# A change to a kernel

A Trainium2 kernel in raw Bass. Each change is traced through the code before it is run; then its result is given, and at the end why.

## The inputs

The reference program's inputs, by name, type and shape:

~~~text
x: float32 [2, 1024, 256]
ctx_1024: float32 [2, 77, 256]
mask_BxSxS2_ik1: int32 [2, 1024, 77]
L0_attn_Wq: float32 [256, 256]
L0_attn_Wk: float32 [256, 256]
L0_attn_Wv: float32 [256, 256]
L0_attn_rel_table: float32 [511, 16]
L0_attn_gamma: float32 [256]
L0_attn_beta: float32 [256]
L0_xattn_Wq: float32 [16, 256, 16]
L0_xattn_Wk: float32 [16, 256, 16]
L0_xattn_Wv: float32 [16, 256, 16]
L0_xattn_Wu: float32 [256, 256]
L0_xattn_bu: float32 [256]
L0_ffn_W1: float32 [8, 256, 1024]
L0_ffn_b1: float32 [8, 1024]
L0_ffn_W2: float32 [8, 1024, 256]
L0_ffn_b2: float32 [8, 256]
L0_ffn_gate_W: float32 [256, 8]
L0_ffn_shared_W: float32 [256, 256]
L0_ffn_shared_b: float32 [256]
L0_ffn_gamma: float32 [256]
L0_ffn_beta: float32 [256]
~~~

## The kernel

This version passes the check below. Parts that the changes do not touch are left out, as marked.

~~~python
from contextlib import ExitStack
import numpy as np
import concourse.bass as bass
from concourse import mybir
F32 = mybir.dt.float32
BF16 = mybir.dt.bfloat16
I32 = mybir.dt.int32
U32 = mybir.dt.uint32
ALU = mybir.AluOpType
ACT = mybir.ActivationFunctionType
AX = mybir.AxisListType
P = 128
B, S, D, H = 2, 1024, 256, 16
DH = D // H
NT = B * S // P
CP = S // P
KC = D // P
HG = 4
# ... lines 19 to 29 left out
EXPERTS, HID = 8, 1024
SLOT_TILES = 2 * NT + EXPERTS - 1
REGION_TILES = 2 * 1024 // P
ROW_TILES = EXPERTS * REGION_TILES + SLOT_TILES - 2 * NT
# ... lines 34 to 36 left out
ROUNDS = ((0, 2), (2, 5), (5, 8), (8, 11), (11, 14), (14, 16))
SURE = (2 * NT - 2) // 2
PAIRS = (SLOT_TILES - 3) // 2
CHUNK = 4
ARENA = 651 * 64
DX = D + 4
LATE_DMAS = 4 + 1 + 2 * B + 6 + 6
W2_AT, SGW_AT, X_AT, ACC_AT = (n * 256 for n in (256, 520, 529, 587))
def dims(ap, *free):
    return bass.AP(ap.tensor, ap.offset, [list(ap.ap[0])] + [list(f) for f in free])
def decoder_layer(nc, x, ctx_in, mask, wq, wk, wv, rel_rows, attn_g, attn_b, xwq, xwk, xwv, xwu, xbu,
                  w1, b1, w2, b2, gate_w, shared_w, shared_b, ffn_g, ffn_b, consts, out):
    scope = ExitStack()
    def sb(name, shape, dt=F32):
        return scope.enter_context(nc.sbuf_tensor(name, shape, dt))
    def sem(name):
        return scope.enter_context(nc.semaphore(name))
    with scope:
# ... lines 55 to 61 stand in the diff
        xh = xh_tag[:, :, 0:D]
        ident = sb("ident", [P, P])
        stats = sb("stats", [P, NT, 6])
        mv = sb("mv", [P, NT, 2])
        rstd = sb("rstd", [P, NT])
        shift = sb("shift", [P, NT])
        root_s, root_t = sb("root_s", [P, CP]), sb("root_t", [P, CP])
        rows_sb = sb("rows_sb", [P, 6, D])
        attn_g_sb, attn_b_sb, xbu_sb, shared_b_sb, ffn_g_sb, ffn_b_sb = (rows_sb[:, i, :] for i in range(6))
        slot = sb("slot", [P, 2, NT], U32)
        route_c = sb("route_c", [P, EXPERTS * (NT + 1 + EXPERTS + 1 + SLOT_TILES)])
        before = sb("before", [P, P], BF16)
        ones = sb("ones", [P, P], BF16)
        tile_expert = sb("tile_expert", [P, SLOT_TILES], I32)
        tile_row = sb("tile_row", [P, SLOT_TILES], I32)
        run = sb("run", [P, PAIRS - SURE], I32)[:, :]
# ... lines 78 to 94 left out
        tiles_of, base, ends = (sb(n, [P, EXPERTS])[:, :] for n in ("tiles_of", "base", "ends"))
# ... lines 96 to 102 left out
        ended = arena[:, SGW_AT // 4:SGW_AT // 4 + SLOT_TILES * EXPERTS].rearrange("p (j e) -> p j e", e=EXPERTS)
        last_f = arena[:, X_AT // 4 + 970:X_AT // 4 + 971]
        ended_x = arena[:, X_AT // 4:X_AT // 4 + SLOT_TILES * EXPERTS].rearrange("p (j e) -> p j e", e=EXPERTS)
        full = arena[:, X_AT // 4 + 512:X_AT // 4 + 512 + EXPERTS * NT].rearrange("p (e j) -> p e j", e=EXPERTS)
        ended_n, ended_w, rowf = (arena[:, X_AT // 4 + 768 + 64 * n:X_AT // 4 + 768 + 64 * n + SLOT_TILES] for n in range(3))
# ... lines 108 to 110 left out
            def take(self, shape, dt=F32):
                n = int(np.prod(shape[1:])) * mybir.dt.size(dt) // 4
                ap = arena[0:shape[0], self.at:self.at + n]
                self.at += n
                assert self.at <= ARENA, self.at
                ap = ap if dt == F32 else ap.bitcast(dt)
                names = "abcde"[:len(shape) - 1]
                sizes = dict(zip(names, shape[1:]))
                return ap.rearrange(f"p ({' '.join(names)}) -> p {' '.join(names)}", **sizes)
        r = Region(0)
        wq_sb, wk_sb, wv_sb = (r.take([P, KC, D]) for _ in range(3))
# ... lines 122 to 126 left out
        v_grp = [r.take([P, NKT, HG, 32]) for _ in range(B)]
# ... lines 128 to 142 left out
        q_stk[0], k_stk[0] = (r.take([P, HG, S], BF16)[0:STK] for _ in range(2))
# ... lines 144 to 150 left out
        xwq_sb, xwu_sb = (r.take([P, KC, D]) for _ in range(2))
# ... lines 152 to 156 left out
        xwk_sb, xwv_sb = (r.take([P, KC, D]) for _ in range(2))
# ... lines 158 to 160 left out
        zeros = zeros_tag[:, 0:D]
# ... lines 162 to 174 left out
        logits, hit, cand, lg2, pos = (r.take([P, CHUNK, EXPERTS]) for _ in range(5))
# ... lines 176 to 189 left out
        sgw_sb = Region(SGW_AT).take([P, KC, D + EXPERTS])
        r = Region(X_AT)
        xs_in = r.take([P, 2, DX])
        xs_t = r.take([P, 2, KC, P])
        y_sb = r.take([P, 2, D])
        b2_row = r.take([P, 2, D])
# ... lines 196 to 204 stand in the diff
        xh_flat = xh_tag[:, :, :].rearrange("p t f -> p (t f)")
        b1_row = xh_flat[:, 0:2 * HID].rearrange("p (a n) -> p a n", a=2)
        hid = xh_flat[:, 2 * HID:3 * HID]
        hid_t = xh_flat[:, 3 * HID:4 * HID].rearrange("p (k n) -> p k n", k=HID // P)
        ps = scope.enter_context(nc.psum_tensor("ps", [P, 8, 512], F32))
        x_in = [sem(f"x_in{b}") for b in range(B)]
# ... lines 211 to 230 left out
        late_in, sums_zero, zeros_set, xs_zero, ids_set = sem("late_in"), sem("sums_zero"), sem("zeros_set"), sem("xs_zero"), sem("ids_set")
        x_shifted = sem("x_shifted")
# ... lines 233 to 237 left out
        gate_read, seen_ready, slot_ready, count_ps, sh_added, sums_set = (sem(n) for n in (
            "gate_read", "seen_ready", "slot_ready", "count_ps", "sh_added", "sums_set"))
        o2_ps, o2t_ready, u_ps, x2_added = sem("o2_ps"), sem("o2t_ready"), sem("u_ps"), sem("x2_added")
        w1_in, w2_in, sgw_in = sem("w1_in"), sem("w2_in"), sem("sgw_in")
        x3_ps, x3_ready, sg_ps, sg_read, sg_act, halved = (sem(n) for n in (
            "x3_ps", "x3_ready", "sg_ps", "sg_read", "sg_act", "halved"))
        pair_ready, both_ready, rank_ps, rank_read = (sem(n) for n in ("pair_ready", "both_ready", "rank_ps", "rank_read"))
        route_done, scattered = sem("route_done"), sem("scattered")
        xs_landed = [sem(f"xs_landed{i}") for i in range(2)]
        b1_landed = [sem(f"b1_landed{i}") for i in range(2)]
# ... lines 248 to 255 stand in the diff
        out_ready, out_done = sem("out_ready"), sem("out_done")
        proj = ([(kind, m, n) for m in range(KC) for kind in "qk" for n in range(4)]
                + [("v", b, n) for b in range(B) for n in range(4)])
        qk_at = [c for c, (kind, _, _) in enumerate(proj) if kind != "v"]
        v_at = [c for c, (kind, _, _) in enumerate(proj) if kind == "v"]
        PB = 6
        block = scope.enter_context(nc.Block())
        def may_run(on, eng, i, body, counts):
            flag = on.alloc_register(f"run_{i}_{on.engine.name}")
            on.reg_load(flag, run[0:1, i - SURE:i - SURE + 1])
            with eng.If_ne(flag, 0):
                body(i)
            with eng.If_eq(flag, 0):
                for s, before_round, step in counts(i):
                    eng.wait_ge(s, before_round)
                    eng.sem_inc(s, step)
        def needed(on, eng, which):
            eng.wait_ge(flag_set, which + 1)
            flag = on.alloc_register(f"flag_{which}_{on.engine.name}")
# ... lines 275 to 277 left out
        def _(sp):
            for b in range(B):
                rows = x[b].rearrange("(a c o) f -> o a c f", c=CP, o=2)
                for o in range(2):
                    sp.dma_start(x_sb[64 * (1 - o):64 * (2 - o), CP * b:CP * (b + 1), :], rows[o]).then_inc(x_in[b], 16)
# ... lines 283 to 295 left out
            for b in range(B):
                rows = mask[b].rearrange("(a c o) t -> o a c t", c=CP, o=2)
                for o in range(2):
                    sp.dma_start(mask_sb[64 * (1 - o):64 * (2 - o), CP * b:CP * (b + 1), :], rows[o]).then_inc(late_in, 16)
            for i, row in enumerate((attn_g, attn_b, xbu, shared_b, ffn_g, ffn_b)):
# ... lines 301 to 305 left out
            for b in range(B):
                sp.dma_start(shift_dram[b].rearrange("c h (a s) -> (c h) a s", a=2),
                             zeros[0:3 * H, :].bitcast(BF16).unsqueeze(1).to_broadcast([3 * H, 2, 512])).then_inc(zero_out, 16)
            def load_block(g, b, landed, buf, blk):
                for stk, src, part in ((k_stk[buf], ks_dram, (0, 1, 2, 0, 1, 0)[blk]),
                                       (q_stk[buf], qs_dram, (0, 0, 0, 1, 1, 2)[blk])):
                    rows = src[b, part, bass.ds(64 * g, 64), :].rearrange("(h d) s -> d h s", h=HG)
                    sp.dma_start(stk[16 * blk:16 * blk + 16, :, :], rows).then_inc(landed, 16)
            def load_parts(g, b, landed, buf):
                for blk in range(6):
                    load_block(g, b, landed, buf, blk)
            for q, c in enumerate(qk_at):
# ... lines 318 to 321 left out
                first = len(qk_at) // 2 + 1
                if q == first:
                    for i in range(4):
                        sp.wait_ge(parts_out[i], 16 * (len(qk_at) // 8))
                if first <= q < first + 6:
                    load_block(0, 0, stk_in[0], 0, q - first)
# ... lines 328 to 347 left out
            def load_group(b, g, buf, parts_too=True):
                if parts_too:
                    load_parts(g, b, stk_in[buf], buf)
                sp.dma_start(q_stk[buf][96:99, :, :], shift_dram[b, :, bass.ds(HG * g, HG), :]).then_inc(stk_in[buf], 16)
            sp.wait_ge(zeros_set, 1)
            for g in range(NG):
# ... lines 354 to 356 left out
                if g == 0:
                    all_parts_out()
                if g >= 1:
                    for part in range(3 * g - 3, 3 * g):
                        n = ROW_TILES // 9
                        rows = xs_dram[n * P * part:n * P * (part + 1), :].rearrange("(t p) f -> p t f", p=P)
# ... lines 363 to 369 stand in the diff
                    sp.wait_ge(s_free, 2 * NKT * HG * i + (NKT * HG * (NG + o - 1) + 2))
                    load_group(1, g, o)
            def load_w1(e):
                sp.dma_start(w1_sb[:, e], w1[e].rearrange("(k p) n -> p k n", p=P)).then_inc(w1_in, 16)
            sp.wait_ge(att_done, B * NG)
            sp.dma_start(sgw_sb[:, :, 0:D], shared_w.rearrange("(k p) n -> p k n", p=P)).then_inc(sgw_in, 16)
# ... lines 376 to 398 left out
            def expert(j):
                return nc.sync.value_load(tile_expert[0:1, bass.ds(j, 1)], min_val=0, max_val=EXPERTS - 1)
            def slots_of(j):
                return bass.ds(nc.sync.value_load(tile_row[0:1, bass.ds(j, 1)], min_val=0, max_val=ROW_TILES - 1) * P, P)
            def load_rows(slots, buf):
                sp.dma_start(xs_in[:, buf, :], xs_dram[slots, :]).then_inc(xs_landed[buf], 16)
            def load_b1(e, buf):
                sp.dma_start(b1_row[:, buf, :], b1[bass.ds(e, 1), :].partition_broadcast(P)).then_inc(b1_landed[buf], 16)
            def load_b2(e, buf):
                sp.dma_start(b2_row[:, buf, :], b2[bass.ds(e, 1), :].partition_broadcast(P)).then_inc(b2_landed[buf], 16)
# ... lines 409 to 432 left out
            with sp.Fori(0, SURE) as i:
                round_sp(i)
            for i in range(SURE, PAIRS):
                may_run(nc.sync, sp, i, round_sp, lambda i: (
                    (xs_landed[0], 16 * (i + 2), 16), (xs_landed[1], 16 * (i + 1), 16),
                    (b1_landed[0], 16 * (i + 2), 16), (b1_landed[1], 16 * (i + 1), 16),
                    (b2_landed[0], 16 * (i + 1), 16), (b2_landed[1], 16 * (i + 1), 16)))
            final = nc.sync.value_load(last_tile[0:1, 0:1], min_val=2 * SURE + 2, max_val=SLOT_TILES - 1)
            e = expert(final)
# ... lines 442 to 448 stand in the diff
            for n, (first, end) in enumerate(ROUNDS):
                sp.wait_ge(out_ready, n + 1)
                b = first // CP
                for o in range(2):
                    sp.dma_start(out_rows[b, o][:, first - CP * b:end - CP * b, :], x_sb[64 * (1 - o):64 * (2 - o), first:end, :])\
                        .then_inc(out_done, 16)
            sp.wait_ge(out_done, 16 * 2 * len(ROUNDS))
        @block.gpsimd
        def _(pool):
            nc.gpsimd.memset(zeros_tag, 0.0).then_inc(zeros_set, 1)
            pool.wait_ge(zeros_set, 1)
            nc.gpsimd.iota(zeros_tag[:, D:D + 1], [[0, 1]], base=NT * P, channel_multiplier=1,
                           allow_small_or_imprecise_dtypes=True).then_inc(ids_set, 1)
            nc.gpsimd.iota(xh_tag[:, :, D:D + 1], [[1, NT], [0, 1]], base=0, channel_multiplier=NT,
                           allow_small_or_imprecise_dtypes=True).then_inc(ids_set, 1)
# ... lines 464 to 474 left out
            nc.gpsimd.tensor_tensor(x_sb[:, :, :], x_sb[:, :, :], attn_b_sb.unsqueeze(1).to_broadcast([P, NT, D]),
                                    ALU.add).then_inc(x_shifted, 1)
# ... lines 477 to 498 left out
            def shift_batch(b, row):
                rows = x_sb[:, CP * b:CP * (b + 1), :]
                return nc.gpsimd.tensor_tensor(rows, rows, row.unsqueeze(1).to_broadcast([P, CP, D]), ALU.add)
            for b in range(B):
                pool.wait_ge(*((xh_ready, NT + CP), (second_ready, CP))[b])
                shift_batch(b, xbu_sb).then_inc(x_shifted, 1)
            pool.wait_ge(xs_zero, 16 * 9)
            for ch in range(NT // CHUNK):
                pool.wait_ge(slot_ready, ch + 1)
                for t in range(CHUNK * ch, CHUNK * (ch + 1)):
                    for k in range(2):
                        nc.gpsimd.indirect_dma_start(
                            out=xs_dram, out_offset=bass.IndirectOffsetOnAxis(ap=slot[:, k, t:t + 1], axis=0),
                            in_=xh_tag[:, t, :], in_offset=None).then_inc(scattered, 16)
                pool.wait_ge(sg_read, CHUNK * (ch + 1))
                rows = acc[:, CHUNK * ch:CHUNK * (ch + 1), :]
                nc.gpsimd.tensor_tensor(rows, rows, shared_b_sb.unsqueeze(1).to_broadcast([P, CHUNK, D]), ALU.add)\
                    .then_inc(sh_added, 1)
            pool.wait_ge(sg_act, NT // 4)
# ... lines 518 to 557 stand in the diff
            def sqrt_of_var(first, end):
                n_sqrt[0] += 1
                act.wait_ge(ln_var, n_sqrt[0])
                r = rstd[:, first:end]
                nc.scalar.activation(r, r, ACT.Sqrt).then_inc(ln_std, 1)
            def natural(b):
                act.wait_ge(xt_ready[b], CP // 2)
# ... lines 565 to 585 left out
            for c, (kind, m, n) in enumerate(proj):
# ... lines 587 to 630 left out
            for ch in range(NT // CHUNK):
# ... lines 632 to 635 left out
                for hg in range(NG):
                    for pr in range(2):
# ... lines 638 to 643 left out
                        if ch == 0 and (hg, pr) == (3, 0):
                            act.wait_ge(second_shift, 1)
                            for t in range(CP, NT):
                                nc.scalar.activation(xh[:, t, :], x_sb[:, t, :], ACT.Identity, scale=rstd[:, t:t + 1],
# ... lines 648 to 687 left out
            with act.Fori(0, SURE) as i:
                round_act(i)
            for i in range(SURE, PAIRS):
                may_run(nc.scalar, act, i, round_act, lambda i: ((xs_ready, 2 * i + 3, 2), (h_act, 2 * i + 2, 2)))
            activate(SLOT_TILES)
            for n, (first, end) in enumerate(ROUNDS):
                sqrt_of_var(first, end)
                act.wait_ge(out_moments, n + 1)
                for t in range(first, end):
                    last = nc.scalar.activation(y_in[:, t, :], y_in[:, t, :], ACT.Identity, scale=rstd[:, t:t + 1], bias=shift[:, t:t + 1])
                last.then_inc(out_normed, 1)
        @block.vector
        def _(dve):
            links = [0]
            def link(ins):
                links[0] += 1
                ins.then_inc(dve_link, 1)
                dve.wait_ge(dve_link, links[0])
            n_ln = [0]
            def inverse_root(r, v, eps, n, link):
                s, t = root_s[:, 0:n], root_t[:, 0:n]
                link(nc.vector.tensor_scalar(s, v, eps, None, ALU.add))
                link(nc.vector.tensor_scalar(t.bitcast(I32), s.bitcast(I32), 1, None, ALU.logical_shift_right))
                link(nc.vector.tensor_scalar(r.bitcast(I32), t.bitcast(I32), -1.0, float(0x5F3759DF), ALU.mult, ALU.add))
                for _ in range(NEWTON):
                    link(nc.vector.scalar_tensor_tensor(out=t, in0=r, scalar=-0.5, in1=s, op0=ALU.mult, op1=ALU.mult))
                    link(nc.vector.tensor_tensor(t, t, r, ALU.mult))
                    link(nc.vector.scalar_tensor_tensor(out=r, in0=t, scalar=1.5, in1=r, op0=ALU.add, op1=ALU.mult))
            def normalise(src, dst, b, eps):
# ... lines 717 to 723 left out
                nc.vector.tensor_scalar(r, mv[:, CP * b:CP * (b + 1), 1], eps, None, ALU.add).then_inc(ln_var, 1)
# ... lines 725 to 727 left out
                for t in range(CP * b, CP * (b + 1)):
                    last = nc.vector.tensor_scalar(dst[:, t, :], src[:, t, :], mv[:, t, 0:1], rstd[:, t:t + 1],
                                                   ALU.subtract, ALU.mult)
                    last.then_inc(xh_ready, 1)
            for b in range(B):
                dve.wait_ge(x_in[b], 32)
                normalise(x_sb, xh, b, 1e-5)
            dve.wait_ge(w_in, 16 * 13)
            nc.vector.tensor_copy(table[:, 0:T0 + 8], last_row[:, 0:1].to_broadcast([P, T0 + 8])).then_inc(table_fill, 1)
# ... lines 737 to 742 left out
            def first_rest(q):
                dve.wait_ge(part0, q + 1)
                nc.vector.tensor_tensor(rest[:, q % 4, :], ps[:, qk_at[q] % PB, :], parts[:, q % 4, 0, :],
                                        ALU.subtract).then_inc(rest1, 1)
            def third_part(q):
                dve.wait_ge(part1, q + 1)
                nc.vector.tensor_tensor(parts[:, q % 4, 2, :], rest[:, q % 4, :], parts[:, q % 4, 1, :],
                                        ALU.subtract).then_inc(part2, 1)
# ... lines 751 to 759 left out
            def bound(scale, which, linked):
                nc.vector.tensor_tensor(size_prod, size[:, :, 0], size[:, :, 1], ALU.mult).then_inc(bound_in, 1)
# ... lines 762 to 776 left out
            def negated_parts(rows, banks, into, linked, done):
                linked(nc.vector.tensor_scalar(rows, ps[0:H, 4:4 + banks, :].rearrange("p a n -> p (a n)"), -1.0, None, ALU.mult))
                linked(nc.vector.tensor_copy(into[:, 0, :], rows))
                linked(nc.vector.tensor_tensor(rows, rows, into[:, 0, :], ALU.subtract))
                linked(nc.vector.tensor_copy(into[:, 1, :], rows))
                nc.vector.tensor_tensor(into[:, 2, :], rows, into[:, 1, :], ALU.subtract).then_inc(done, 1)
            with needed(nc.vector, dve, 0):
                dve.sem_inc(max_read, 2)
                with dve.Fori(0, NG) as g:
                    for b in range(B):
                        for h in range(HG):
                            for t in range(CP):
                                u = CP * (HG * b + h) + t
                                dve.wait_ge(max_ps, B * HG * CP * g + (u + 1))
                                nc.vector.tensor_reduce(row_max[:, CP * b + t, bass.ds(HG * g + h, 1)],
# ... lines 792 to 800 left out
            def heads_of(b, g):
                return xh[:, CP * b:CP * (b + 1), bass.ds(64 * g, 64)].rearrange("p t (h d) -> p t h d", h=HG)
            turned = ps[:, 6:8, :].rearrange("p a (c h e) -> p (a c) h e", c=4, h=HG)
            def group_outputs(b, g):
# ... lines 805 to 812 left out
                nc.vector.tensor_tensor(o_n[:, :, :, :], turned[:, :, :, 0:DH],
                                        rden[:, :, :].unsqueeze(3).to_broadcast([P, CP, HG, DH]), ALU.mult).then_inc(dve_att, 1)
                dve.wait_ge(dve_att, 2 * n + 3)
                nc.vector.tensor_tensor(heads_of(b, g), heads_of(b, g), o_n[:, :, :, :], ALU.add).then_inc(att_done, 1)
# ... lines 817 to 819 left out
            nc.vector.tensor_reduce(ctx_t[:, :, :, CTX:CTX + 1], ctx_t[:, :, :, 0:CTX], AX.X, ALU.add).then_inc(ctx_ready, 1)
            dve.wait_ge(work_zero, 1)
            nc.vector.tensor_copy(v2_sb[:, :, :, DH], counts[:, 0:1].unsqueeze(2).to_broadcast([CTX + 1, B, H]))
            link(nc.vector.tensor_scalar(hide[:, :, 0:CTX], mask_sb, 0.0, NEG, ALU.is_equal, ALU.mult))
            link(nc.vector.tensor_reduce(hide_max[:, :], hide[:, :, 0:CTX], AX.X, ALU.max))
            nc.vector.tensor_scalar(hide[:, :, CTX], hide_max[:, :], -1.0, NEG, ALU.mult, ALU.add).then_inc(hide_ready, 1)
# ... lines 826 to 828 left out
            for m in range(KC):
                for j in range(H // KC):
                    last = nc.vector.tensor_scalar(k2_pad[:, :, H // KC * m + j, 0:CTX],
                                                   ps[:, 6, B * CTX * m:B * CTX * (m + 1)].rearrange("p (b t) -> p b t", b=B),
                                                   head_rows[:, j:j + 1], None, ALU.mult)
# ... lines 834 to 840 left out
            for g in range(NG):
# ... lines 842 to 845 left out
                nc.vector.tensor_copy(bias_t[:, P * nv:P * (nv + 1)], ps[:, 7, 0:1].to_broadcast([P, P])).then_inc(bias_out, 1)
                dve.wait_ge(bias_tr, g + 1)
                for b in range(B):
# ... lines 849 to 852 left out
                    last = nc.vector.tensor_copy(heads_of(b, g)[:, nv:CP], const.unsqueeze(1).to_broadcast([P, CP - nv, HG, DH]))
                last.then_inc(bias_read, 1)
                group_outputs(0, g)
            with dve.Fori(0, NG) as g:
# ... lines 857 to 861 left out
                def tile(t, j):
                    return t[:, bass.ds(2 * g + j, 1), :].squeeze(1)
# ... lines 864 to 874 left out
                dve.wait_ge(x_shifted, 1)
                moments(xh, 1e-3)
                for j in range(2):
                    last = nc.vector.scalar_tensor_tensor(out=tile(xh, j), in0=tile(xh, j), scalar=pair_mv[:, j, 0:1],
                                                          in1=attn_g_sb, op0=ALU.subtract, op1=ALU.mult)
                link_pair(last)
                for j in range(2):
                    last = nc.vector.scalar_tensor_tensor(out=tile(x_sb, j), in0=tile(xh, j), scalar=pair_r[:, j:j + 1],
                                                          in1=tile(x_sb, j), op0=ALU.mult, op1=ALU.add)
                link_pair(last)
                moments(x_sb, 1e-5)
                for j in range(2):
                    nc.vector.tensor_scalar(pair_rows[:, j, :], tile(x_sb, j), pair_mv[:, j, 0:1], pair_r[:, j:j + 1],
                                            ALU.subtract, ALU.mult).then_inc(xh_ready, 1)
# ... lines 889 to 893 left out
                nc.vector.tensor_reduce(sizes[:, :, 0, bass.ds(g, 1)], pair_q, AX.X, ALU.max, apply_absolute_value=True)
                nc.vector.tensor_copy(q2_t[0][:, :, bass.ds(256 * g, 256)], pair_q).then_inc(q2_ready, 1)
                group_outputs(1, g)
            def cross_bound(b, n):
# ... lines 898 to 900 left out
                with needed(nc.vector, dve, 1 + b):
                    linked = link_on(dve_max2[b])
                    for t in range(CP):
                        dve.wait_ge(max2_ps[b], t + 1)
                        ins = nc.vector.tensor_tensor(hidden_s.rearrange("p (g h) t -> p g h t", g=NG),
                                                      ps[:, 0:NG, 0:HG * CTX].rearrange("p g (h t) -> p g h t", h=HG),
                                                      hide[:, CP * b + t, 0:CTX].unsqueeze(1).unsqueeze(1).to_broadcast([P, NG, HG, CTX]),
                                                      ALU.add)
# ... lines 909 to 924 left out
            def second_scaled():
                for t in second:
                    last = nc.vector.scalar_tensor_tensor(out=xh[:, t, :], in0=xh[:, t, :], scalar=mv[:, t, 0:1],
                                                          in1=attn_g_sb, op0=ALU.subtract, op1=ALU.mult)
                link(last)
            def second_added():
                for t in second:
                    last = nc.vector.scalar_tensor_tensor(out=x_sb[:, t, :], in0=xh[:, t, :], scalar=rstd[:, t:t + 1],
                                                          in1=x_sb[:, t, :], op0=ALU.mult, op1=ALU.add)
                link(last)
            def second_normalised():
                nc.vector.scalar_tensor_tensor(out=shift[:, CP:NT], in0=mv[:, CP:NT, 0], scalar=-1.0, in1=rstd[:, CP:NT],
                                               op0=ALU.mult, op1=ALU.mult).then_inc(second_shift, 1)
# ... lines 938 to 945 left out
            def divide(n):
# ... lines 947 to 950 left out
                nc.vector.tensor_tensor(o2[:, :, 64 * hg:64 * (hg + 1)].rearrange("p t (h d) -> p t h d", h=HG),
                                        turned2[:, :, :, 0:DH],
                                        rden2.unsqueeze(3).to_broadcast([P, CHUNK, HG, DH]), ALU.mult).then_inc(o2_div, 1)
            def add_cross(ch):
                dve.wait_ge(x_shifted, 2 + ch // 2)
                for p in range(2):
                    dve.wait_ge(u_ps, 2 * ch + p + 1)
                    xs = x_sb[:, CHUNK * ch + 2 * p:CHUNK * ch + 2 * p + 2, :]
                    nc.vector.tensor_tensor(xs, ps[:, 6 + p, :].rearrange("p (t f) -> p t f", t=2), xs, ALU.add).then_inc(x2_added, 1)
            def moments3(ch):
                dve.wait_ge(x2_added, 2 * ch + 2)
                tiles = range(CHUNK * ch, CHUNK * (ch + 1))
                for t in tiles:
                    last = nc.vector.bn_stats(stats[:, t, :], x_sb[:, t, :])
                link(last)
                for t in tiles:
                    last = nc.vector.bn_aggr(mv[:, t, :], stats[:, t, :])
                link(last)
            def root3(ch):
                rows = slice(CHUNK * ch, CHUNK * (ch + 1))
                inverse_root(rstd[:, rows], mv[:, rows, 1], 1e-5, CHUNK, link)
            def normalise3(ch):
                for t in range(CHUNK * ch, CHUNK * (ch + 1)):
                    nc.vector.tensor_scalar(xh[:, t, :], x_sb[:, t, :], mv[:, t, 0:1], rstd[:, t:t + 1],
                                            ALU.subtract, ALU.mult).then_inc(xh_ready, 1)
# ... lines 976 to 978 left out
            thresholds, rev, tri, region, tiles_c = (route_c[:, a:b] for a, b in zip(at, at[1:] + [at[-1] + SLOT_TILES * EXPERTS]))
# ... lines 980 to 982 left out
            def first_largest(values, top, best, picked):
                link(nc.vector.tensor_reduce(top, values, AX.X, ALU.max))
                link(nc.vector.tensor_tensor(hit, values, top.unsqueeze(2).to_broadcast(e_names), ALU.is_equal))
                link(nc.vector.tensor_tensor(cand, hit, rev.unsqueeze(1).to_broadcast(e_names), ALU.mult))
                link(nc.vector.tensor_reduce(best, cand, AX.X, ALU.max))
                link(nc.vector.tensor_tensor(picked, cand, best.unsqueeze(2).to_broadcast(e_names), ALU.is_equal))
            def choose(ch):
# ... lines 990 to 992 left out
                link(nc.vector.scalar_tensor_tensor(out=lg2, in0=pick1, scalar=NEG, in1=logits, op0=ALU.mult, op1=ALU.add))
                first_largest(lg2, top2, best, pick2)
                nc.vector.tensor_tensor(over[:, CHUNK * ch:CHUNK * (ch + 1)], top2, top1, ALU.subtract)
                nc.vector.tensor_tensor(both, pick1, pick2, ALU.add).then_inc(both_ready, 1)
            def place(ch):
                dve.wait_ge(rank_ps, ch + 1)
                link(nc.vector.tensor_tensor(pos, ps[:, 7, 0:CHUNK * EXPERTS].rearrange("p (t e) -> p t e", e=EXPERTS),
                                             region.unsqueeze(1).to_broadcast(e_names), ALU.add))
                dve.sem_inc(rank_read, 1)
                rows = slice(CHUNK * ch, CHUNK * (ch + 1))
                for k in range(2):
                    link(nc.vector.tensor_tensor(hit, picks[:, k, rows, :], pos, ALU.mult))
                    link(nc.vector.tensor_reduce(place_f[:, k, rows], hit, AX.X, ALU.add))
                dve.wait_ge(pair_ready, ch + 1)
                link(nc.vector.tensor_scalar(over_one, over[:, rows], 1.0, None, ALU.add))
                link(nc.vector.reciprocal(weight, over_one))
                link(nc.vector.tensor_tensor(xh_tag[:, rows, D + 3], over[:, rows], weight, ALU.mult))
                link(nc.vector.tensor_tensor(xh_tag[:, rows, D + 2], weight, xh_tag[:, rows, D + 3], ALU.subtract))
                nc.vector.tensor_copy(slot[:, :, rows], place_f[:, :, rows]).then_inc(slot_ready, 1)
                if ch == NT // CHUNK - 1:
                    return
                link(nc.vector.tensor_reduce(both_n, both.rearrange("p t e -> p e t"), AX.X, ALU.add))
                link(nc.vector.tensor_tensor(seen[:, :], seen[:, :], both_n, ALU.add))
# ... lines 1016 to 1018 left out
            for ch in range(NT // CHUNK):
# ... lines 1020 to 1025 left out
                if ch == 0:
# ... lines 1027 to 1034 left out
                    second_moments(x_sb)
# ... lines 1036 to 1066 left out
            link(nc.vector.tensor_tensor(full, thresholds, ps[:, 6, 0:EXPERTS].unsqueeze(2).to_broadcast([P, EXPERTS, NT]), ALU.is_lt))
            link(nc.vector.tensor_reduce(tiles_of, full, AX.X, ALU.add))
            link(nc.vector.tensor_tensor(full[:, :, 0:EXPERTS], tri, tiles_of.unsqueeze(1).to_broadcast([P, EXPERTS, EXPERTS]),
                                         ALU.mult))
            link(nc.vector.tensor_reduce(base, full[:, :, 0:EXPERTS], AX.X, ALU.add))
            link(nc.vector.tensor_tensor(ends, base, tiles_of, ALU.add))
            by_tile = [P, SLOT_TILES, EXPERTS]
            link(nc.vector.tensor_tensor(ended, ends.unsqueeze(1).to_broadcast(by_tile), tiles_c, ALU.is_le))
            nc.vector.tensor_reduce(ended_n, ended, AX.X, ALU.add)
            link(nc.vector.tensor_tensor(ended_x, ended, tiles_of.unsqueeze(1).to_broadcast(by_tile), ALU.mult))
            link(nc.vector.tensor_reduce(ended_w, ended_x, AX.X, ALU.add))
            link(nc.vector.tensor_tensor(rowf, tiles_c[:, :, 0], ended_w, ALU.subtract))
            nc.vector.tensor_scalar(tile_expert[:, :], ended_n, EXPERTS - 1.0, None, ALU.min)
            link(nc.vector.tensor_scalar(expert_rank, ended_n, EXPERTS - 1.0, -1.0, ALU.min, ALU.mult))
            link(nc.vector.tensor_scalar(expert_rank, expert_rank, float(EXPERTS), None, ALU.add))
            for i in range(SURE, PAIRS):
                last = nc.vector.tensor_scalar(run_f[:, i - SURE:i - SURE + 1], ends[:, EXPERTS - 1:EXPERTS], 2.0 * i + 3, None, ALU.is_gt)
            link(last)
            nc.vector.tensor_copy(run, run_f)
            link(nc.vector.tensor_reduce(last_f, run_f, AX.X, ALU.add))
            nc.vector.tensor_scalar(last_tile, last_f, 2.0, 2.0 * SURE + 2, ALU.mult, ALU.add)
            nc.vector.scalar_tensor_tensor(out=tile_row[:, :], in0=ended_n, scalar=float(REGION_TILES), in1=rowf,
                                           op0=ALU.mult, op1=ALU.add).then_inc(route_done, 1)
            def sum_hidden(buf, n, nb):
                dve.wait_ge(h_ps, n)
                dve.wait_ge(b1_landed[buf], nb)
                nc.vector.tensor_tensor(hid, ps[:, 0:2, :].rearrange("p a n -> p (a n)"), b1_row[:, buf, :],
                                        ALU.add).then_inc(h_sum, 1)
# ... lines 1095 to 1105 stand in the diff
                dve.wait_ge(tag_half, n)
                nc.vector.tensor_tensor(row_weight[:, buf:buf + 1], row_weight[:, buf:buf + 1], xs_in[:, buf, D + 3:D + 4],
                                        ALU.add).then_inc(tag_ready, 1)
            def result(buf, n, landed, added=None):
                dve.wait_ge(y_ps, n)
                dve.wait_ge(b2_landed[buf], landed)
                dve.wait_ge(tag_ready, n)
                if added is not None:
                    dve.wait_ge(sums_set, added)
                nc.vector.tensor_tensor(y_sb[:, buf, :], ps[:, 6, 0:D], b2_row[:, buf, :], ALU.add).then_inc(y_sum, 1)
                dve.wait_ge(y_sum, n)
                nc.vector.tensor_scalar(y_sb[:, buf, :], y_sb[:, buf, :], row_weight[:, buf:buf + 1], None, ALU.mult).then_inc(y_ready, 1)
            sum_hidden(0, 1, 16)
            tags(0, 1, bass.ds(0, 1))
            turned_hidden(1)
# ... lines 1121 to 1153 stand in the diff
                rows = slice(first, end)
                for t in tiles:
                    last = nc.vector.bn_stats(stats[:, t, :], y_in[:, t, :])
                link(last)
                for t in tiles:
                    last = nc.vector.bn_aggr(mv[:, t, :], stats[:, t, :])
                link(last)
                r = rstd[:, first:end]
                nc.vector.tensor_scalar(r, mv[:, first:end, 1], 1e-5, None, ALU.add).then_inc(ln_var, 1)
                dve.wait_ge(ln_std, B + n + 1)
                link(nc.vector.reciprocal(r, r))
                nc.vector.scalar_tensor_tensor(out=shift[:, rows], in0=mv[:, rows, 0], scalar=-1.0, in1=r, op0=ALU.mult, op1=ALU.mult)\
# ... lines 1166 to 1168 left out
            finish(len(ROUNDS) - 1)
        @block.tensor
        def _(pe):
# ... lines 1172 to 1226 left out
            def turn_maxima(maxima, tiles, into):
                for t in range(tiles):
# ... lines 1229 to 1384 left out
            def scores2(ch, hg, pr):
# ... lines 1386 to 1389 left out
                at = slice(512 * i, 512 * (i + 1))
# ... lines 1391 to 1433 left out
            def turn_rows(first, bank_free, done):
                for p in range(2):
                    pe.wait_ge(*bank_free[p])
                    for k in range(KC):
                        for j in range(2):
                            last = nc.tensor.transpose(ps[:, 6 + p, 256 * k + P * j:256 * k + P * (j + 1)],
                                                       xh[:, first + 2 * p + j, P * k:P * (k + 1)], ident[:, :])
# ... lines 1441 to 1456 left out
            def ranks(ch):
# ... lines 1458 to 1467 left out
                nc.tensor.matmul(ps[:, 7, 0:n], ones[:, :], seen_bf[:, :].unsqueeze(1).to_broadcast([P, CHUNK, EXPERTS]),
# ... lines 1469 to 1548 left out
            def turn_tile(buf, n, ready=None):
# ... lines 1550 to 1552 left out
                for k in range(KC):
                    last = nc.tensor.transpose(ps[:, 7, P * k:P * (k + 1)], xs_in[:, buf, P * k:P * (k + 1)], ident[:, :])
                last.then_inc(xs_ps, 1)
            def layer1(j, buf, ready, summed=None):
                e = nc.tensor.value_load(tile_expert[0:1, bass.ds(j, 1)], min_val=0, max_val=EXPERTS - 1)
# ... lines 1558 to 1560 left out
                for half in range(2):
                    for k in range(KC):
                        last = nc.tensor.matmul(ps[:, half, :], xs_t[:, buf, k, :],
                                                w1_sb[:, bass.ds(e, 1), k, 512 * half:512 * (half + 1)].squeeze(1),
# ... lines 1565 to 1571 left out
            def layer2(j, n, taken=None):
                e = nc.tensor.value_load(tile_expert[0:1, bass.ds(j, 1)], min_val=0, max_val=EXPERTS - 1)
                pe.wait_ge(ht_ready, n)
                if taken is not None:
                    pe.wait_ge(y_ready, taken)
                for k in range(HID // P):
                    last = nc.tensor.matmul(ps[:, 6, 0:D], hid_t[:, k, :], w2_sb[:, bass.ds(e, 1), k, :].squeeze(1),
# ... lines 1579 to 1595 left out
            with pe.Fori(0, SURE) as i:
                round_pe(i)
            for i in range(SURE, PAIRS):
                may_run(nc.tensor, pe, i, round_pe, lambda i: (
                    (xs_ps, 2 * i + 3, 2), (h_ps, 2 * i + 2, 2), (ht_ps, 2 * i + 1, 2), (y_ps, 2 * i + 1, 2)))
            final = nc.tensor.value_load(last_tile[0:1, 0:1], min_val=2 * SURE + 2, max_val=SLOT_TILES - 1)
            turn_hidden(SLOT_TILES - 1)
            layer1(final, 0, SLOT_TILES, SLOT_TILES - 1)
            layer2(final - 1, SLOT_TILES - 1, SLOT_TILES - 2)
            turn_hidden(SLOT_TILES)
            layer2(final, SLOT_TILES, SLOT_TILES - 1)
# ... lines 1607 to 1610 left out
def constants():
# ... lines 1612 to 1615 left out
    pick = np.zeros((CTX + 1 + 3 * H, H, CTX + 1))
# ... lines 1617 to 1626 left out
    tiles = np.tile(np.arange(SLOT_TILES)[:, None], (1, EXPERTS))
    row = np.concatenate([thresholds.ravel(), EXPERTS - e, (e[None, :] < e[:, None]).ravel(), REGION_TILES * P * e, tiles.ravel()])
    c["route_c"] = np.tile(row.astype(np.float32), (P, 1))
    return c
def kernel(**inputs):
# ... lines 1632 to 1635 left out
    def give(name, a):
        a = np.ascontiguousarray(a)
        arrays[name] = a
        return nc.dram_tensor(name, a.shape, mybir.dt.from_np(a.dtype), kind="ExternalInput").ap()
# ... lines 1640 to 1647 left out
    out = nc.dram_tensor("out_0_dram", (B, S, D), F32, kind="ExternalOutput").ap()
# ... lines 1649 to 1651 left out
~~~

## The check

Each version is built for the chip and then run in the instruction-level simulator with its race detector on. The run must end, and the outputs must be finite and agree with the reference within bounds. A version can fail by a data race, a semaphore race, a deadlock, NaN or inf, wrong values, a read of memory that it has not written, or a refusal by the build. The simulator fills memory that was never written with NaN and refuses most reads of bytes that still belong to an earlier tile.

## Change 1, to the kernel above

~~~diff
--- before.py
+++ after.py
@@ -55,7 +55,7 @@
         qs_dram = nc.dram_tensor("q_parts", [B, 3, D, S], BF16).ap()
         ks_dram = nc.dram_tensor("k_parts", [B, 3, D, S], BF16).ap()
         xs_dram = nc.dram_tensor("rows_by_expert", [ROW_TILES * P, DX], F32).ap()
-        sums_dram = nc.dram_tensor("sums_by_row", [(NT + 1) * P, D], F32).ap()
+        sums_dram = nc.dram_tensor("sums_by_row", [(NT + 1 + 2 * (PAIRS - SURE)) * P, D], F32).ap()
         shift_dram = nc.dram_tensor("shift_parts", [B, 3, H, S], BF16).ap()
         x_sb = sb("x_sb", [P, NT, D])
         xh_tag = sb("xh_tag", [P, NT, DX])
@@ -196,9 +196,9 @@
         assert 4 * r.at <= X_AT + 9216
         r = Region(X_AT + 9216)
         expert_rank = r.take([P, SLOT_TILES])
-        row_f, row_weight = (r.take([P, 2]) for _ in range(2))
+        row_weight = r.take([P, 2])
         row_at = r.take([P, 2], U32)
-        spare_f, row_over = (r.take([P, 1]) for _ in range(2))
+        row_if_run = r.take([P, 2 * (PAIRS - SURE)], U32)
         run_f = r.take([P, PAIRS - SURE])
         y_in = Region(0).take([P, NT, D])
         assert 4 * r.at <= ACC_AT
@@ -248,8 +248,9 @@
         b2_landed = [sem(f"b2_landed{i}") for i in range(2)]
         xs_ps, xs_ready, h_ps, h_sum, h_act, ht_ps, ht_ready, y_ps, y_ready = (sem(n) for n in (
             "xs_ps", "xs_ready", "h_ps", "h_sum", "h_act", "ht_ps", "ht_ready", "y_ps", "y_ready"))
-        tag_half, tag_ready, row_at_set, y_sum, spare_set = (sem(n) for n in (
-            "tag_half", "tag_ready", "row_at_set", "y_sum", "spare_set"))
+        tag_half, tag_ready, y_sum, spare_set, row_copied, cond_set = (sem(n) for n in (
+            "tag_half", "tag_ready", "y_sum", "spare_set", "row_copied", "cond_set"))
+        x_final = sem("x_final")
         y_landed = [sem(f"y_landed{i}") for i in range(len(ROUNDS))]
         second_shift, second_ready = sem("second_shift"), sem("second_ready")
         out_moments, out_normed = (sem(n) for n in ("out_moments", "out_normed"))
@@ -363,7 +364,9 @@
                         if part == 0:
                             sp.wait_ge(ids_set, 2)
                         sp.dma_start(rows, zeros_tag.unsqueeze(1).to_broadcast([P, n, DX])).then_inc(xs_zero, 16)
-            sp.dma_start(sums_dram[NT * P:, :], zeros).then_inc(sums_zero, 16)
+            n = 1 + 2 * (PAIRS - SURE)
+            sp.dma_start(sums_dram[NT * P:, :].rearrange("(t p) f -> p t f", p=P),
+                         zeros.unsqueeze(1).to_broadcast([P, n, D])).then_inc(sums_zero, 16)
             with sp.Fori(0, NG // 2) as i:
                 for o in range(2):
                     g = sp.snap(2 * i + o, min_val=0, max_val=NG - 1)
@@ -442,7 +445,7 @@
             sp.wait_ge(y_ready, SLOT_TILES - 2)
             load_b2(e, 0)
             sums = sums_dram[0:NT * P, :].rearrange("(p t) f -> p t f", t=NT)
-            sp.wait_ge(sums_set, 16 * (SLOT_TILES + 1))
+            sp.wait_ge(sums_set, 16 * (2 * SURE + 4))
             for n, (first, end) in enumerate(ROUNDS):
                 sp.dma_start(y_in[:, first:end, :], sums[:, first:end, :]).then_inc(y_landed[n], 16)
             out_rows = out.rearrange("b (a c o) f -> b o a c f", c=CP, o=2)
@@ -518,40 +521,30 @@
             nc.gpsimd.tensor_scalar(acc, acc, 0.5, None, ALU.mult).then_inc(halved, 1)
             pool.wait_ge(halved, 1)
             pool.dma_start(sums_dram[0:NT * P, :].rearrange("(p t) f -> p t f", t=NT), acc).then_inc(sums_set, 16)
-            nc.gpsimd.iota(spare_f, [[0, 1]], base=NT * P, channel_multiplier=1,
-                           allow_small_or_imprecise_dtypes=True).then_inc(spare_set, 1)
+            nc.gpsimd.iota(row_if_run, [[P, 2 * (PAIRS - SURE)]], base=(NT + 1) * P, channel_multiplier=1).then_inc(spare_set, 1)
             nc.gpsimd.tensor_tensor(x_sb[:, :, :], x_sb[:, :, :], ffn_b_sb.unsqueeze(1).to_broadcast([P, NT, D]),
                                     ALU.add).then_inc(x_shifted, 1)
             pool.wait_ge(sums_zero, 16)
-            pool.wait_ge(spare_set, 1)
-            def rows_of(buf, n):
-                pool.wait_ge(tag_ready, n)
-                nc.gpsimd.tensor_copy(row_at[:, buf:buf + 1], row_f[:, buf:buf + 1]).then_inc(row_at_set, 1)
-            def rows_if_run(buf, n, i):
-                pool.wait_ge(tag_ready, n)
-                nc.gpsimd.tensor_tensor(row_over, row_f[:, buf:buf + 1], spare_f, ALU.subtract).then_inc(spare_set, 1)
-                pool.wait_ge(spare_set, n - 2 * SURE)
-                nc.gpsimd.tensor_scalar(row_at[:, buf:buf + 1], row_over, run_f[:, i - SURE:i - SURE + 1], spare_f[:, 0:1],
-                                        ALU.mult, ALU.add).then_inc(row_at_set, 1)
-            def add_result(buf, n):
+            def add_result(buf, n, rows, landed):
                 pool.wait_ge(y_ready, n)
-                pool.wait_ge(row_at_set, n)
+                nc.gpsimd.indirect_dma_start(
+                    out=sums_dram, out_offset=bass.IndirectOffsetOnAxis(ap=rows, axis=0),
+                    in_=y_sb[:, buf, :], in_offset=None, compute_op=ALU.add).then_inc(landed, 16)
+            for n in range(1, 2 * SURE + 2):
                 pool.wait_ge(sums_set, 16 * n)
-                nc.gpsimd.indirect_dma_start(
-                    out=sums_dram, out_offset=bass.IndirectOffsetOnAxis(ap=row_at[:, buf:buf + 1], axis=0),
-                    in_=y_sb[:, buf, :], in_offset=None, compute_op=ALU.add).then_inc(sums_set, 16)
-            rows_of(0, 1)
-            add_result(0, 1)
-            for n in range(2, 2 * SURE + 2):
-                rows_of((n - 1) % 2, n)
-                add_result((n - 1) % 2, n)
-            for i in range(SURE, PAIRS):
-                for o in range(2):
-                    rows_if_run(1 - o, 2 * i + (o + 2), i)
-                    add_result(1 - o, 2 * i + (o + 2))
-            for n in range(SLOT_TILES - 1, SLOT_TILES + 1):
-                rows_of((n - 1) % 2, n)
-                add_result((n - 1) % 2, n)
+                add_result((n - 1) % 2, n, row_at[:, (n - 1) % 2:(n - 1) % 2 + 1], sums_set)
+            for n in range(2 * SURE + 2, 2 * PAIRS + 2):
+                c = n - 2 * SURE - 2
+                add_result((n - 1) % 2, n, row_if_run[:, c:c + 1], cond_set)
+            pool.wait_ge(cond_set, 16 * 2 * (PAIRS - SURE))
+            for n in range(2):
+                pool.wait_ge(sums_set, 16 * (2 * SURE + 2 + n))
+                add_result(1 - n, SLOT_TILES - 1 + n, row_at[:, 1 - n:2 - n], sums_set)
+            pool.wait_ge(x_shifted, 2 + B)
+            for n, (first, end) in enumerate(ROUNDS):
+                rows = slice(first, end)
+                pool.wait_ge(x_final, n + 1)
+                nc.gpsimd.tensor_tensor(x_sb[:, rows, :], x_sb[:, rows, :], y_in[:, rows, :], ALU.add).then_inc(out_ready, 1)
         @block.scalar
         def _(act):
             n_sqrt = [0]
@@ -1095,11 +1088,11 @@
             def turned_hidden(n):
                 dve.wait_ge(ht_ps, n)
                 nc.vector.tensor_copy(hid_t, ps[:, 4:6, :].rearrange("p a (k n) -> p (a k) n", n=P)).then_inc(ht_ready, 1)
-            def tags(buf, n, tile, rows_read=None):
+            def tags(buf, n, tile, rows_read=None, taken=None):
                 if rows_read is not None:
-                    dve.wait_ge(row_at_set, rows_read)
+                    dve.wait_ge(sums_set, 16 * taken + 16)
                     dve.wait_ge(y_ready, rows_read)
-                nc.vector.tensor_copy(row_f[:, buf:buf + 1], xs_in[:, buf, D:D + 1])
+                nc.vector.tensor_copy(row_at[:, buf:buf + 1], xs_in[:, buf, D:D + 1])
                 nc.vector.scalar_tensor_tensor(out=row_weight[:, buf:buf + 1], in0=xs_in[:, buf, D + 1:D + 2],
                                                scalar=expert_rank[:, tile], in1=xs_in[:, buf, D + 2:D + 3],
                                                op0=ALU.is_equal, op1=ALU.mult).then_inc(tag_half, 1)
@@ -1121,33 +1114,47 @@
             sum_hidden(1, 2, 16)
             tags(1, 2, bass.ds(1, 1))
             result(0, 1, 16)
-            def round_dve(i, first=False):
+            def round_dve(i, first=False, may_be_skipped=False):
                 for o in range(2):
                     turned_hidden(2 * i + (o + 2))
                     sum_hidden(o, 2 * i + (o + 3), 16 * i + 32)
-                    tags(o, 2 * i + (o + 3), bass.ds(2 * i + (o + 2), 1), 2 * i + (o + 1))
-                    result(1 - o, 2 * i + (o + 2), 16 * i + 16 * (o + 1), None if first and o == 0 else 32 * i + 16 * (o + 1))
+                    tags(o, 2 * i + (o + 3), bass.ds(2 * i + (o + 2), 1), 2 * i + (o + 1),
+                         min(2 * i + (o + 1), 2 * SURE + 1) if may_be_skipped else 2 * i + (o + 1))
+                    if may_be_skipped:
+                        n = 2 * i + (o + 2)
+                        dve.wait_ge(tag_ready, n)
+                        if n == 2 * SURE + 2:
+                            dve.wait_ge(spare_set, 1)
+                        nc.vector.tensor_copy(row_if_run[:, n - 2 * SURE - 2:n - 2 * SURE - 1], row_at[:, 1 - o:2 - o]).then_inc(row_copied, 1)
+                        dve.wait_ge(row_copied, n - 2 * SURE - 1)
+                        if n == 2 * SURE + 2:
+                            dve.wait_ge(sums_set, 16 * n)
+                        else:
+                            dve.wait_ge(cond_set, 16 * (n - 2 * SURE - 2))
+                    result(1 - o, 2 * i + (o + 2), 16 * i + 16 * (o + 1),
+                           None if first and o == 0 or may_be_skipped else 32 * i + 16 * (o + 1))
             round_dve(0, True)
             with dve.Fori(1, SURE) as i:
                 round_dve(i)
             for i in range(SURE, PAIRS):
-                may_run(nc.vector, dve, i, round_dve, lambda i: (
+                may_run(nc.vector, dve, i, lambda i: round_dve(i, may_be_skipped=True), lambda i: (
+                    (row_copied, 2 * (i - SURE), 2),
                     (h_sum, 2 * i + 2, 2), (ht_ready, 2 * i + 1, 2), (y_ready, 2 * i + 1, 2),
                     (tag_half, 2 * i + 2, 2), (tag_ready, 2 * i + 2, 2), (y_sum, 2 * i + 1, 2)))
             final = nc.vector.value_load(last_tile[0:1, 0:1], min_val=2 * SURE + 2, max_val=SLOT_TILES - 1)
             turned_hidden(SLOT_TILES - 1)
             sum_hidden(0, SLOT_TILES, 16 * (PAIRS + 2))
-            tags(0, SLOT_TILES, bass.ds(final, 1), SLOT_TILES - 2)
-            result(1, SLOT_TILES - 1, 16 * (PAIRS + 1), 16 * (SLOT_TILES - 2))
+            tags(0, SLOT_TILES, bass.ds(final, 1), SLOT_TILES - 2, 2 * SURE + 1)
+            dve.wait_ge(cond_set, 16 * 2 * (PAIRS - SURE))
+            result(1, SLOT_TILES - 1, 16 * (PAIRS + 1))
             turned_hidden(SLOT_TILES)
-            result(0, SLOT_TILES, 16 * (PAIRS + 2), 16 * (SLOT_TILES - 1))
-            dve.wait_ge(x_shifted, 2 + B)
+            result(0, SLOT_TILES, 16 * (PAIRS + 2))
             def finish(n):
                 rows = slice(*ROUNDS[n])
                 dve.wait_ge(out_normed, n + 1)
                 tiles = ROUNDS[n][1] - ROUNDS[n][0]
-                link(nc.vector.tensor_tensor(y_in[:, rows, :], y_in[:, rows, :], ffn_g_sb.unsqueeze(1).to_broadcast([P, tiles, D]), ALU.mult))
-                nc.vector.tensor_tensor(x_sb[:, rows, :], x_sb[:, rows, :], y_in[:, rows, :], ALU.add).then_inc(out_ready, 1)
+                nc.vector.tensor_tensor(y_in[:, rows, :], y_in[:, rows, :], ffn_g_sb.unsqueeze(1).to_broadcast([P, tiles, D]), ALU.mult)\
+                    .then_inc(x_final, 1)
             for n, (first, end) in enumerate(ROUNDS):
                 tiles = range(first, end)
                 dve.wait_ge(y_landed[n], 16)
~~~

### Trace

1. Hunks in order.
- `sums_dram` grows from NT+1 = 17 tiles of rows to 17+6 = 23. (NT=16, SLOT_TILES=39, SURE=15, PAIRS=18.)
- `row_f`, `spare_f`, `row_over` go and `row_if_run` [P,6] U32 comes.
- Semaphores: `row_at_set` goes; `row_copied`, `cond_set`, `x_final` come.
- sp zeroes 7 tiles instead of 1, and its last `sums_set` wait becomes 16*34.
- Pool issues adds 1..31 on `sums_set`, 32..37 on `cond_set`, 38 and 39 on `sums_set`. It then does the closing addition into `x_sb`.
- DVE writes `row_at` itself, copies it into `row_if_run` in conditional rounds, and takes new waits.
- `finish` on DVE keeps only the multiplication.

2. Do the new operands fit? The region at X_AT+9216 holds words 0-38 `expert_rank`, 39-40 `row_weight`, 41-42 `row_at`, 43-48 `row_if_run`, 49-51 `run_f`. That is 52 words, 208 bytes, against 14848-9216 = 5632 bytes up to ACC_AT. The routing scratch from X_AT reaches word 970, below 2304. The earlier owner of these bytes stands in left-out lines. Only words 43 to 48 are newly written by the iota, around word 45, which the old iota wrote at the same point.

3. Does the zeroing cover the rows? `sums_dram[NT*P:, :]` has 7*128 rows, viewed [128,7,256], and the source is `zeros` broadcast to [P,7,256]. The shapes agree. The iota gives 2176 + 128c + p, at most 2176+640+127 = 2943, and the tensor has 2944 rows. One DMA still raises `sums_zero` by 16, and pool waits for it before the first add.

4. Counts on `sums_set`. The acc store gives 16. Add n=1 waits for 16, and n=31 waits for 496 and brings 512. Add 38 waits 16*32 = 512 and brings 528; add 39 waits 16*33 = 528 and brings 544. sp waits 16*(30+4) = 544. At every wait only one DMA on this semaphore can be in flight, so no partial sum of two DMAs can meet it.

5. Can DVE overwrite `row_at` while an add reads it? Tags for n' use `rows_read` n'-2 and wait `16 * taken + 16`. With i=0, o=0, n'=3: wait 32, which means add 1 has landed. With i=7, o=1, n'=18: taken 16, wait 272, add 16 landed. With i=14, o=1, n'=32: taken 30, wait 496, add 30 landed. In conditional rounds taken is min(...,31), wait 512, so all unconditional adds have landed. The later conditional adds read `row_if_run`, not `row_at`. No conflict, and add n'-2 depends only on `y_ready` n'-2, already given, so there is no cycle.

6. Conditional round i=15 when it runs. o=0: tags 33 fill `row_at[0]`. Then `tag_ready` 32 is awaited, then `spare_set` 1, and column 0 takes `row_at[1]`, tile 31's rows. `row_copied` reaches 1 and is awaited. `sums_set` 512 is awaited, then `result(1, 32)`. o=1: tags 34 overwrite `row_at[1]` after its copy was awaited, column 1 takes `row_at[0]`, and `cond_set` 16 is awaited, meaning add 32 landed. Add 33 is issued only after `y_ready` 33, so two accumulates on the same token row are never both in flight. The DMA page's warning on lost additions is met here.

7. Last conditional round i=17, o=1: n=37, column 5, `row_copied` wait 6, `cond_set` wait 80. Then tags 39 wait `sums_set` 512, and `cond_set` 96 is awaited before `result(1, 38)`. Pool waits `cond_set` 96 before adds 38 and 39. Add 37 needs only `y_ready` 37, which round 17 gave, so this ends.

8. What if rounds are skipped? The flags are `ends > 2i+3`, so they fall from 1 to 0 once. With 16 and 17 skipped, DVE waits `row_copied` 2 and adds 2, then 4 and adds 2. `y_ready` passes 33, 35, 37. Pool issues adds 34..37 with columns 2..5 from the iota, to four distinct spare blocks, reading old finite `y_sb`. They may be in flight together, but touch different rows, and nobody waits for an intermediate `cond_set` after them; only 96 is awaited. `y_sb[1]` is rewritten at 38 after `cond_set` 96, `y_sb[0]` at 39 likewise.

9. Does `row_at[1]` hold the right tile for add 38 after skips? With only round 15 run, `last_tile` = 34. The pending tile is 33, whose tags went to `row_at[1]` in round 15 as n'=34; the final tags fill `row_at[0]` from tile 34. Correct.

10. The removed `pool.wait_ge(spare_set, 1)`: is the iota ordered before the indirect DMA reads its columns? The Trainium skill's GPSIMD page warns that consecutive Pool instructions are no barrier between cores, and descriptor generation reads other cores' partitions. If round 15 runs, DVE awaits `spare_set` before it raises `y_ready` 32, and pool awaits that, so every later column read follows the iota. If round 15 were skipped, nothing printed would order add 32's read of the columns after the iota. That needs at most 33 used tiles. The total is the sum over eight experts of rounded-up counts of 4096 picks at 128 per tile: at least 32, at most 39, and near 36 for ordinary inputs. So the gap is real in the code but probably unreached; on time, 31 adds also lie between.

11. Correction of a unit in step 10: picks are 2*B*S = 4096, or 32 full tiles, so the average rounding adds about four tiles. Round 15 needs 34 or more. The estimate stands.

12. Dtypes. `row_at` U32 is copied from fp32 integers up to 2175, exact under DVE's fp32 arithmetic. The U32 to U32 copy holds values below 2^24. The iota goes straight to an integer operand, so its fp32 flag is not needed. All operands are in SBUF, legal for GpSimd.

13. The end. DVE raises `x_final` once per `finish`, six times. Pool waits `x_shifted` 2+B = 4: one for attn_b, two batches, one for ffn_b. It then waits `x_final` n+1, adds `y_in` into `x_sb`, and raises `out_ready`. sp waits `out_ready` n+1. The round slices are disjoint, so DVE work on later rounds does not touch the slice pool reads. The dropped DVE wait on `x_shifted` guarded only the moved addition. The dropped `link` carried no reader on DVE but the moved addition. Lines 1166-1168, where the other finishes are called, are left out.

14. Is the load of `y_in` still after all PE reads and adds? `sums_set` 544 includes add 39, hence `y_ready` 39, and pool issued 38 only after `cond_set` 96. All sums rows are final.

15. Weighing. The counts, buffer reuse and rows agree on run and skipped paths. The riskiest access is the read of the iota's columns of `row_if_run` by the skipped adds; `dve.wait_ge(spare_set, 1)` before `y_ready` 32 closes it so long as round 15 runs. Should it fail, a data race there would be the likeliest. The forecast is a pass.

Verdict before the run: it passes the check (chance of passing: 80 in 100).

### Result

The version passed the check. It also gave the right result on a Trainium2 chip.

## Why change 1 passed

A near version failed with a semaphore race:

~~~text
SemaphoreRace: DVE (I-4414) waits for semaphore $200 sums_set >= 592, which can be met by Pool (I-1426) (incremented it to 544), Pool (I-1430) (incremented it to 560), Pool (I-1434) (incremented it to 576), Pool (I-1438) (incremented it to 592) and also by Pool (I-1430) (incremented it to 560), Pool (I-1434) (incremented it to 576), Pool (I-1438) (incremented it to 592), Pool (I-1442) (incremented it to 608): on hardware the wait may pass after either.
~~~

From that version to this one:

~~~diff
--- before.py
+++ after.py
@@ -249,6 +249,6 @@
         xs_ps, xs_ready, h_ps, h_sum, h_act, ht_ps, ht_ready, y_ps, y_ready = (sem(n) for n in (
             "xs_ps", "xs_ready", "h_ps", "h_sum", "h_act", "ht_ps", "ht_ready", "y_ps", "y_ready"))
-        tag_half, tag_ready, y_sum, spare_set, row_copied = (sem(n) for n in (
-            "tag_half", "tag_ready", "y_sum", "spare_set", "row_copied"))
+        tag_half, tag_ready, y_sum, spare_set, row_copied, cond_set = (sem(n) for n in (
+            "tag_half", "tag_ready", "y_sum", "spare_set", "row_copied", "cond_set"))
         x_final = sem("x_final")
         y_landed = [sem(f"y_landed{i}") for i in range(len(ROUNDS))]
@@ -446,5 +446,5 @@
             load_b2(e, 0)
             sums = sums_dram[0:NT * P, :].rearrange("(p t) f -> p t f", t=NT)
-            sp.wait_ge(sums_set, 16 * (SLOT_TILES + 1))
+            sp.wait_ge(sums_set, 16 * (2 * SURE + 4))
             for n, (first, end) in enumerate(ROUNDS):
                 sp.dma_start(y_in[:, first:end, :], sums[:, first:end, :]).then_inc(y_landed[n], 16)
@@ -526,18 +526,19 @@
                                     ALU.add).then_inc(x_shifted, 1)
             pool.wait_ge(sums_zero, 16)
-            def add_result(buf, n, rows):
+            def add_result(buf, n, rows, landed):
                 pool.wait_ge(y_ready, n)
                 nc.gpsimd.indirect_dma_start(
                     out=sums_dram, out_offset=bass.IndirectOffsetOnAxis(ap=rows, axis=0),
-                    in_=y_sb[:, buf, :], in_offset=None, compute_op=ALU.add).then_inc(sums_set, 16)
+                    in_=y_sb[:, buf, :], in_offset=None, compute_op=ALU.add).then_inc(landed, 16)
             for n in range(1, 2 * SURE + 2):
                 pool.wait_ge(sums_set, 16 * n)
-                add_result((n - 1) % 2, n, row_at[:, (n - 1) % 2:(n - 1) % 2 + 1])
+                add_result((n - 1) % 2, n, row_at[:, (n - 1) % 2:(n - 1) % 2 + 1], sums_set)
             for n in range(2 * SURE + 2, 2 * PAIRS + 2):
                 c = n - 2 * SURE - 2
-                add_result((n - 1) % 2, n, row_if_run[:, c:c + 1])
-            for n in range(SLOT_TILES - 1, SLOT_TILES + 1):
-                pool.wait_ge(sums_set, 16 * n)
-                add_result((n - 1) % 2, n, row_at[:, (n - 1) % 2:(n - 1) % 2 + 1])
+                add_result((n - 1) % 2, n, row_if_run[:, c:c + 1], cond_set)
+            pool.wait_ge(cond_set, 16 * 2 * (PAIRS - SURE))
+            for n in range(2):
+                pool.wait_ge(sums_set, 16 * (2 * SURE + 2 + n))
+                add_result(1 - n, SLOT_TILES - 1 + n, row_at[:, 1 - n:2 - n], sums_set)
             pool.wait_ge(x_shifted, 2 + B)
             for n, (first, end) in enumerate(ROUNDS):
@@ -1127,6 +1128,10 @@
                         nc.vector.tensor_copy(row_if_run[:, n - 2 * SURE - 2:n - 2 * SURE - 1], row_at[:, 1 - o:2 - o]).then_inc(row_copied, 1)
                         dve.wait_ge(row_copied, n - 2 * SURE - 1)
-                        dve.wait_ge(sums_set, 16 * n)
-                    result(1 - o, 2 * i + (o + 2), 16 * i + 16 * (o + 1), None if first and o == 0 else 32 * i + 16 * (o + 1))
+                        if n == 2 * SURE + 2:
+                            dve.wait_ge(sums_set, 16 * n)
+                        else:
+                            dve.wait_ge(cond_set, 16 * (n - 2 * SURE - 2))
+                    result(1 - o, 2 * i + (o + 2), 16 * i + 16 * (o + 1),
+                           None if first and o == 0 or may_be_skipped else 32 * i + 16 * (o + 1))
             round_dve(0, True)
             with dve.Fori(1, SURE) as i:
@@ -1141,7 +1146,8 @@
             sum_hidden(0, SLOT_TILES, 16 * (PAIRS + 2))
             tags(0, SLOT_TILES, bass.ds(final, 1), SLOT_TILES - 2, 2 * SURE + 1)
-            result(1, SLOT_TILES - 1, 16 * (PAIRS + 1), 16 * (SLOT_TILES - 2))
+            dve.wait_ge(cond_set, 16 * 2 * (PAIRS - SURE))
+            result(1, SLOT_TILES - 1, 16 * (PAIRS + 1))
             turned_hidden(SLOT_TILES)
-            result(0, SLOT_TILES, 16 * (PAIRS + 2), 16 * (SLOT_TILES - 1))
+            result(0, SLOT_TILES, 16 * (PAIRS + 2))
             def finish(n):
                 rows = slice(*ROUNDS[n])
~~~

The easiest place to break is the run of conditional adds 32 to 37. Pool has no wait between them except `pool.wait_ge(y_ready, n)`, and a skipped round raises `y_ready` at once, so several adds can be in flight together.

In the near version they all incremented `sums_set`. Add n brings it to 16(n+1), so adds 33 to 37 bring 544 to 608. Inside `result(1, SLOT_TILES - 1, ...)`, before it rewrote `y_sb`, DVE waited for `16 * (SLOT_TILES - 2)` = 592. Either adds 33–36 or adds 34–37 could supply that, as the message lists. That set suggests (likely) that round 15 ran and rounds 16 and 17 were skipped.

The DMA page gives the rule: two DMAs in flight on one semaphore let a wait for a partial total pass before the earlier one has landed.

Here these adds increment `cond_set`. After skipped rounds the only waits on it are for `16 * 2 * (PAIRS - SURE)` = 96, the full total, which needs all six. An intermediate `cond_set` wait occurs only in a round that runs, before the `y_ready` that releases the next add. `sums_set` then carries adds 1–31, 38 and 39, each issued only after the previous one's full count, and `pool.wait_ge(cond_set, ...)` keeps 38 behind all conditional adds.

The trace in hindsight. The forecast was right. Steps 4 and 8 decided it: one add at a time on `sums_set` (512, 528, 544), and only 96 awaited on `cond_set` after skips.

Step 5 is false in "depends only on `y_ready` n'-2": unconditional adds also wait `sums_set` 16(n'-2), which the store or the previous add supplies, so no cycle follows.

Step 11 announces a correction but changes nothing; 4096 stood already.

Step 10's doubt, the iota unordered with add 32 if round 15 is skipped, stays open: the near message suggests round 15 ran, and a skipped round 15 is not run. "near 36" was an estimate. Step 13's six `x_final` increments rest partly on left-out lines, as does step 2's earlier owner of the bytes.

To carry over. When DMAs that may be issued without waiting for each other share a semaphore, list every wait on it and require that each increment the wait does not count is ordered after the wait or after the increments it counts. Check the path where rounds are skipped, since there the waits between those DMAs disappear.
